# A change to a kernel

A Trainium2 kernel in raw Bass. Each change is traced through the code before it is run; then its result is given, and at the end why.

## The inputs

From the reference program:

~~~python
kernel_name = 'mk_xattn_ffn_d2_seqx_r8_412e62'
~~~

The reference program's inputs, by name, type and shape:

~~~text
x: float32 [8, 128, 256]
ctx_2048: float32 [8, 128, 256]
L0_xattn_encoding: float32 [2, 1, 1, 256, 8]
L0_xattn_Wq: float32 [128, 128]
L0_xattn_bq: float32 [128]
L0_xattn_Wk: float32 [128, 128]
L0_xattn_bk: float32 [128]
L0_xattn_Wv: float32 [128, 128]
L0_xattn_bv: float32 [128]
L0_xattn_Wm: float32 [128, 128]
L0_xattn_bm: float32 [128]
L0_ffn_router_weight: float32 [16, 256]
L0_ffn_e_bias: float32 [16]
L0_ffn_w_up: float32 [16, 256, 128]
L0_ffn_w_down: float32 [16, 128, 256]
L0_ffn_shared_up: float32 [256, 512]
L0_ffn_shared_down: float32 [512, 256]
L1_xattn_Wq: float32 [256, 256]
L1_xattn_Wk: float32 [256, 256]
L1_xattn_Wv: float32 [256, 256]
L1_ffn_W: float32 [256, 256]
L1_ffn_bias: float32 [256]
L1_ffn_rw1: float32 [64, 256]
L1_ffn_rb1: float32 [64]
L1_ffn_rw2: float32 [32, 64]
L1_ffn_rb2: float32 [32]
L1_ffn_A: float32 [16, 16, 256]
L1_ffn_B: float32 [16, 256, 16]
L1_ffn_gates: float32 [16]
~~~

## The kernel

This version passes the check below. Parts that the changes do not touch are left out, as marked.

~~~python
import itertools
import math
from contextlib import ExitStack
import numpy as np
import concourse.bass as bass
from concourse import mybir
F32 = mybir.dt.float32
BF16 = mybir.dt.bfloat16
I32 = mybir.dt.int32
ALU = mybir.AluOpType
ACT = mybir.ActivationFunctionType
AX_X = mybir.AxisListType.X
P = 128
NB = 8
D = 256
HD = 8
LN_EPS = 1e-5
RMS_EPS = 1e-6
SCALE = HD ** -0.5
TERMS = 6
ROWS = 64
MAX_ROW = 46
VROW = 40
QUADS = 4
SETS = 3
PAIRS = 8
NE = 16
INTER = 128
SHARED = 512
NCH = NE + SHARED // INTER
TOK = NB * P
HALF = TOK // 2
RH = 64
# ... lines 34 to 56 left out
def build(nc, t, out):
    with ExitStack() as ctx:
        def sb(name, shape, dt=F32):
            return ctx.enter_context(nc.sbuf_tensor(name, shape, dt))
        def sem(name):
            return ctx.enter_context(nc.semaphore(name))
        psum = ctx.enter_context(nc.psum_tensor("psum", [P, 8, 512], F32))
# ... lines 64 to 70 left out
        xn = [sb(f"xn{i}", [P, D]) for i in range(2)]
# ... lines 72 to 90 left out
        vt = [sb(f"vt{i}", [P, 2, 16, VROW]) for i in range(2)]
# ... lines 92 to 102 left out
        xnT = low_flat[:, 0:2 * TOK].rearrange("p (f n) -> p f n", f=2)
# ... lines 104 to 111 left out
        before = sb("before", [P, P], BF16)
# ... lines 113 to 137 left out
        xT1 = sb("xT1", [P, 2, P])
        sq = sb("sq", [P, 2 * D])
# ... lines 140 to 152 left out
        nrb1 = sb("nrb1", [2 * RH, 2])
        eh = sb("eh", [2 * RH, HALF // 2])
        zh = sb("zh", [2 * RH, HALF // 2])
# ... lines 156 to 168 left out
        misc_full = sem("misc_full")
        misc_free = sem("misc_free")
        st_full = sem("st_full")
        exp_done = sem("exp_done")
        pv_done = sem("pv_done")
# ... lines 174 to 208 left out
        wide_done = sem("wide_done")
# ... lines 210 to 213 left out
        x_copied = sem("x_copied")
# ... lines 215 to 245 left out
        stacked_v = sem("stacked_v")
# ... lines 247 to 262 left out
        def misc(u):
            return psum[:, 4 + (u % 3 if u < A_END else u % 2), :]
# ... lines 265 to 281 left out
        def tile_w(n, t_):
            at = 2 * (n % 2) + t_
# ... lines 284 to 293 left out
        def gather_buf(b, k):
            at = (2 * b + k) * D + (2 * b + k >= NB) * (NCH - NE) * INTER
# ... lines 296 to 331 left out
        for use_ in PROLOGUE:
            PRO_AT[use_] = N_PRO
            N_PRO += banks_of(use_)
        A_AT, A_END = {}, N_PRO
        for b_ in range(NB):
# ... lines 337 to 340 left out
        def first_use(start, uses, steps, flags, b):
            if isinstance(b, int):
                return start + sum(count(uses, steps, flags, x) for x in range(b))
            per = count(uses, steps, flags, 1)
            return start + count(uses, steps, flags, 0) - per + per * b
        CHUNK = NCH // 4
        FFN_IN = 16 * (2 * 4 + 2)
        B_EARLY = 6
# ... lines 349 to 358 stand in the diff
            return B_END + C_PRO.index((kind, b)) + 1
# ... lines 360 to 408 stand in the diff
            return ((0, 1, 2, 3), (4, 5), (6, 7))[n]
        def dh_cols(n):
            return (slice(0, 2 * P), slice(0, P), slice(P, 2 * P))[n]
        def xt_bank(b):
            return psum[:, 4 + b % 2, :]
        wm_bank, lg_bank, rank_bank = psum[:, 6, 0:D], psum[:, 7, 0:NB * NE], psum[:, 6, 0:P + NE]
# ... lines 415 to 433 left out
        def take_third(eng, par, tens=slice(0, 2)):
# ... lines 435 to 588 left out
        def _(pe):
# ... lines 590 to 676 left out
            def a_use(use, bank, u):
                kind, b = use[0:2]
                late = any(u == A_AT["v+wm", x] + 3 for x in range(NB - 1))
# ... lines 680 to 700 left out
            for b in range(NB):
                for spot in range(2 * PAIRS):
                    step = spot // 2
# ... lines 704 to 715 left out
            def transposes(blocks, bank):
                for n, blk in enumerate(blocks):
                    last = nc.tensor.transpose(bank[:, n * P:(n + 1) * P], blk, eye[:])
                last.then_inc(misc_full, 1)
# ... lines 720 to 815 left out
            for n in range(2 * N_SHARED):
# ... lines 817 to 819 left out
                if n in (3, 4):
# ... lines 821 to 827 stand in the diff
            def d_use(kind, n, bank):
                if kind == "dxT":
                    pe.wait_ge(xn_ready, 3 * NB + n + 1)
                    transposes([d_xn(n)[:, f * P:(f + 1) * P] for f in range(2)], bank)
# ... lines 832 to 838 stand in the diff
                            last = nc.tensor.matmul(bank[RH * (i % 2):RH * (i % 2) + RH, at:at + P], w1[:, f, :],
                                                    xnT[:, f, b * P:(b + 1) * P], start=(f == 0), stop=(f == 1))
                    last.then_inc(misc_full, 1)
                else:
                    pe.wait_ge(silu_done, 1 + 2 * n)
                    for j in range(4):
# ... lines 845 to 864 stand in the diff
                elif kind == "qT":
                    transposes([qkn[:, 0, f * P:(f + 1) * P] for f in range(2)], bank)
                elif kind == "v":
# ... lines 868 to 870 left out
                    last.then_inc(misc_full, 1)
# ... lines 872 to 874 left out
            def scores_c(b, k):
                par = b % SETS
                pe.wait_ge(exp_done, NB * PAIRS + b * C_STEPS + k)
                if k == 0:
                    for half in range(2):
                        pe.wait_ge(keys_c[par][half], 16 * (b // SETS + 1))
                        if b:
# ... lines 882 to 889 stand in the diff
                            at, rows = 2 * pp + ch, slice(ROWS * s, ROWS * s + ROWS)
                            last = nc.tensor.matmul(exp_buf(k)[:, s, at * P:(at + 1) * P],
# ... lines 892 to 895 left out
            def pv_c(b, par, k):
                pe.wait_ge(exp_done, NB * PAIRS + b * C_STEPS + k + 2)
                if k % 2 == 0:
                    pe.wait_ge(pv_free, NB + 2 * b + k // 2 + 1)
                v = vt[par][:].rearrange("m a h r -> m (a h) r")
                for pp in range(2):
                    for j in range(4):
                        h = 4 * pp + j
                        at = 4 * (j % 2) + 2 * pp + j // 2
                        g = 2 * (k % 2) + pp
                        last = nc.tensor.matmul(pv_bank(k // 2)[32 * j:32 * j + 32, g * P:(g + 1) * P],
                                                v[:, 8 * k + h, 8:40], prob[k % 2][:, at * P:(at + 1) * P],
                                                start=True, stop=True)
                last.then_inc(pv_done, 1)
# ... lines 910 to 959 left out
            def place_queries(part, made):
                pe.wait_ge(made, NB + 1)
                for g, kp in itertools.product(range(4), range(2)):
                    rows = slice(32 * g, 32 * g + 32)
                    last = nc.tensor.matmul(psum[:, 4 + g, kp * D:(kp + 1) * D],
                                            place[rows, part, 16 * kp:16 * kp + 16, :].rearrange("c l t -> c (l t)"),
                                            parts[0][rows, 0, part, :], start=(part == 0 and kp == 0), stop=(part == 2),
                                            skip_group_check=True)
# ... lines 968 to 974 stand in the diff
            pe.wait_ge(relu_done, 3 * N_SHARED)
            pro_use("xT", 1)
            pro_use("q", 1)
            pe.wait_ge(misc_free, pro_gone("q", 0))
            pe.wait_ge(y_out, TILE_PAIRS)
            pro_use("qT", 0)
# ... lines 981 to 983 left out
            place_queries(1, mid_done)
# ... lines 985 to 1031 stand in the diff
                if b >= 2:
                    pe.wait_ge(wt_done, b - 1)
                    pe.wait_ge(result, min(b - 1, N_RAW))
# ... lines 1035 to 1039 left out
            def delta(b):
                pe.wait_ge(wt_done, b + 1)
                for f in range(2):
# ... lines 1043 to 1071 stand in the diff
                    flip_wxa(b + 1)
                delta(b)
        @block.scalar
        def _(act):
            def exps(b, k):
                act.wait_ge(st_full, b * PAIRS + k + 1)
                nc.scalar.activation(prob[(b * PAIRS + k) % 3][:], exp_buf(k).rearrange("p a n -> p (a n)"), ACT.Exp,
                                     scale=SCALE).then_inc(exp_done, 1)
            def first_parts(b):
# ... lines 1081 to 1083 left out
                nc.scalar.copy(parts[b % 2][:, :, 0, :], qk[:]).then_inc(hi_done, 1)
            def second_parts(b):
                act.wait_ge(rest_done, b + 1)
                nc.scalar.copy(parts[b % 2][:, :, 1, :], qk_rest[:]).then_inc(mid_done, 1)
            def take_values(b):
                u = A_AT["v+wm", b - 1]
                act.wait_ge(misc_full, u + 1)
                if b >= 2:
                    act.wait_ge(pv_done, QUADS * (b - 1))
# ... lines 1093 to 1126 left out
            def activate(c, g):
# ... lines 1128 to 1130 left out
                nc.scalar.activation(rel[n % 2][:, 0:width], psum[:, n % 2, 0:width], ACT.Relu).then_inc(relu_done, 1)
# ... lines 1132 to 1140 left out
            nc.scalar.activation(sc[:], sc[:], ACT.Exp, scale=-1.0).then_inc(sig_ready, 1)
            def square_keys(p):
                act.wait_ge(k_full, p + 1)
                nc.scalar.activation(k_squares(p), psum[:, p, :], ACT.Square).then_inc(k_squared, 1)
                nc.scalar.copy(k_flat(p), psum[:, p, :]).then_inc(k_raw, 1)
# ... lines 1146 to 1151 left out
            def keys_mid(p):
                act.wait_ge(k_rest, p + 1)
                nc.scalar.copy(k_parts(p)[:, :, 1, :], qk_rest[:]).then_inc(k_mid, 1)
# ... lines 1155 to 1174 left out
            for n in range(TILE_PAIRS):
                if n + 1 < TILE_PAIRS:
                    take_weights(n + 1)
                wide = len(tiles_of(n)) * P
                act.wait_ge(u_full, n + 1)
                nc.scalar.activation(rel[n % 2][:, 0:wide], psum[:, n % 2, 0:wide], ACT.Relu).then_inc(r_done, 1)
                act.wait_ge(r_done, n + 1)
                nc.scalar.activation(act2[n % 2][:, 0:wide], rel[n % 2][:, 0:wide], ACT.Square).then_inc(s_done, 1)
# ... lines 1183 to 1191 left out
            def squares(b, full, bank):
                act.wait_ge(misc_full, full)
                nc.scalar.activation(sq[:, 0:D], bank[:, 0:D], ACT.Square).then_inc(sq_done, 1)
            def guess_roots(b):
                act.wait_ge(ss_ready, b + 1)
                nc.scalar.activation(log_s[:], ss[b % 2][:], ACT.Ln, bias=eps_v[:, b:b + 1], scale=1.0
                                     ).then_inc(log_done, 1)
                act.wait_ge(log_done, 2 * b + 1)
                nc.scalar.activation(guess[b % 2][:, 0, :], log_s[:], ACT.Exp, bias=lead[:], scale=-0.5
                                     ).then_inc(log_done, 1)
                act.wait_ge(log_done, 2 * b + 2)
                nc.scalar.activation(guess[b % 2][:, 1, :], guess[b % 2][:, 0, :], ACT.Square).then_inc(guessed, 1)
            def first_parts_c(full, bank, par, gone):
                act.wait_ge(misc_full, full)
                if gone == 0:
                    act.wait_ge(placed, 4)
                elif gone is not None:
                    act.wait_ge(parts_c[par], gone * 48)
                nc.scalar.copy(parts[par][:, 0, 0, :], bank[:, 0:D]).then_inc(hi_done, 1)
# ... lines 1211 to 1216 stand in the diff
                               ).then_inc(stacked_a, 1)
            def pro_split(b):
                act.wait_ge(parts_out[b], parts_count(NB - 2 + b))
                first_parts_c(pro_full("qT", b), pro_bank("qT", b), b, None)
                second_parts_c(pro_gone("qT", b), b)
            squares(0, pro_full("q", 0), pro_bank("q", 0))
            guess_roots(0)
            squares(1, pro_full("q", 1), pro_bank("q", 1))
            pro_split(0)
            guess_roots(1)
# ... lines 1227 to 1248 stand in the diff
                nc.scalar.activation(ln_log[:, blocks], ln_v[:, blocks], ACT.Ln).then_inc(ln_step, 1)
                act.wait_ge(ln_step, 3 * j + 1)
                nc.scalar.activation(ln_g[:, 0, blocks], ln_log[:, blocks], ACT.Exp, bias=lead[:], scale=-0.5
                                     ).then_inc(ln_step, 1)
                act.wait_ge(ln_step, 3 * j + 2)
                nc.scalar.activation(ln_g[:, 1, blocks], ln_g[:, 0, blocks], ACT.Square).then_inc(ln_step, 1)
# ... lines 1255 to 1309 stand in the diff
            take_wxa(1)
            gap_exp(1)
# ... lines 1312 to 1314 left out
        def _(pool):
            steps = Steps(pool, pool_step)
            def rotate(ready):
                pool.wait_ge(misc_free, ready)
# ... lines 1319 to 1325 left out
            def negate(ready, half):
                pool.wait_ge(misc_free, ready)
# ... lines 1328 to 1335 left out
            nc.gpsimd.memset(vt[1][:], 0.0).then_inc(init, 1)
# ... lines 1337 to 1366 left out
            for b in range(NB):
# ... lines 1368 to 1371 left out
                if b + 3 < NB:
                    rotate(A_AT["k", b + 3] + 1)
                    rest(b + 3, (b + 3) % 2)
                    if b + 4 < NB:
                        pool.wait_ge(misc_free, PRO_AT["q", 2] + 1 if b == 0 else A_AT["q", b + 2] + 1)
# ... lines 1377 to 1426 left out
            for b in range(NB):
                pool.wait_ge(xn_ready, 3 * NB + b + 1)
# ... lines 1429 to 1435 stand in the diff
        def _(dve):
            steps = Steps(dve, dve_step)
            def rsqrt(o, var, scale, eps, n, work=None):
                v, a = work or (rs_v[:, 0:n], rs_a[:, 0:n])
                steps.then(nc.vector.tensor_scalar(v, var, scale * ROOT_GAIN ** 2,
# ... lines 1441 to 1474 left out
            def factors(ten, bank):
# ... lines 1476 to 1479 left out
                last.then_inc(misc_free, 1)
# ... lines 1481 to 1483 left out
            def row_max(pair, s, bank):
                half, p4 = pair // 4, pair % 4
                nc.vector.tensor_reduce(mx[:, half, :, 4 * s + p4:4 * s + p4 + 1],
                                        bank.rearrange("n (b m) -> n b m", b=2), AX_X, ALU.max).then_inc(misc_free, 1)
            def take_maxT(half, bank):
                nc.vector.tensor_copy(mT[:, half, :], bank.bitcast(BF16)[0:24, 0:D]).then_inc(misc_free, 1)
# ... lines 1490 to 1493 left out
            def flip(b):
                dve.wait_ge(pv_done, b * QUADS + QUADS)
# ... lines 1496 to 1713 left out
            def take_turned(n):
                dve.wait_ge(t_full, n + 1)
                nc.vector.tensor_copy(tile_xT(n), psum[:, 6 + n % 2, :]).then_inc(t_done, 1)
            def take_tile_y(n):
# ... lines 1718 to 1720 left out
                nc.vector.tensor_copy(used(tile_y(n), n), used(psum[:, 2 + n % 2, :], n)).then_inc(y_out, 1)
            def add_experts(first, n):
                for b in range(first, first + n):
                    dve.wait_ge(gathered[b], 32)
                for k in range(2):
                    for b in range(first, first + n):
                        last = nc.vector.scalar_tensor_tensor(
                            out=xall[:, b, :], in0=gather_buf(b, k), scalar=weight[:, k, b:b + 1], in1=xall[:, b, :],
                            op0=ALU.mult, op1=ALU.add)
                    steps.then(last)
            def attend_norm(first, n, added=False):
                if not added:
                    add_experts(first, n)
                steps.then(bn_stats_of(first, n))
                for b in range(first, first + n):
                    last = nc.vector.bn_aggr(mv[:, b, :], stats[:, b, :])
                steps.then(last)
                steps.then(nc.vector.tensor_scalar(eps_v[:, first:first + n], mv[:, first:first + n, 1],
                                                   HD * RMS_EPS, HD * RMS_EPS * LN_EPS, ALU.mult, ALU.add))
            def center(b, par):
                nc.vector.tensor_scalar(xn[par][:], xall[:, b, :], mv[:, b, 0:1], None, ALU.subtract
                                        ).then_inc(xn_ready, 1)
# ... lines 1743 to 1748 left out
            def scale_keys(p):
                dve.wait_ge(k_raw, p + 1)
                nc.vector.tensor_tensor(heads(k_flat(p)), heads(k_flat(p)), rope_ab[:, 0, 0, 64 * p:64 * p + 64
                                        ].unsqueeze(2).broadcast_to((P, 64, HD)), ALU.mult).then_inc(k_scaled, 1)
# ... lines 1753 to 1762 left out
            def scale_queries(b, bank):
# ... lines 1764 to 1769 left out
                nc.vector.tensor_tensor(heads(qkn[:, 0]), heads(bank[:, 0:D]),
                                        rs[:].unsqueeze(2).broadcast_to((P, 32, HD)), ALU.mult).then_inc(misc_free, 1)
            def c_use(kind, par, bank, b):
                if kind == "xT":
                    nc.vector.tensor_copy(xT1[:], bank[:, 0:D].rearrange("p (f n) -> p f n", f=2)
# ... lines 1775 to 1785 stand in the diff
                    dve.wait_ge(lo_done, NB + b)
                    if b == 0:
                        dve.wait_ge(k_lo, CTX_PAIRS)
                    nc.vector.tensor_tensor(qk_rest[:, 0, :], bank[:, 0:D], parts[par][:, 0, 0, :], ALU.subtract
                                            ).then_inc(misc_free, 1)
                elif kind == "v":
                    nc.vector.tensor_copy(vt[par][:].rearrange("m a h r -> m (a h) r")[:, :, 8:16],
                                          bank[:, 0:D].rearrange("m (h d) -> m h d", d=HD)).then_inc(misc_free, 1)
                else:
                    nc.vector.tensor_tensor(rows_of(b), bank[:, 0:D], rows_of(b), ALU.add).then_inc(misc_free, 1)
            def divide_c(b, i):
                dve.wait_ge(pv_done, NB * QUADS + b * C_STEPS + 2 * (i + 1))
# ... lines 1798 to 1807 left out
            def c_pro(use):
                dve.wait_ge(misc_full, pro_full(*use))
                c_use(use[0], use[1] % 2, pro_bank(*use), use[1])
            def stack_placed(g):
                dve.wait_ge(placed, g + 1)
                nc.vector.tensor_copy(qstk[0][:, 2 * g:2 * g + 2, :].rearrange("p k n -> p (k n)"), psum[:, 4 + g, :]
                                      ).then_inc(stacked_v, 1)
# ... lines 1815 to 1836 left out
            attend_norm(1, 1)
            center(1, 1)
            sum_squares(0)
            c_pro(("xT", 1))
            scale_queries(0, pro_bank("q", 0))
# ... lines 1842 to 1859 stand in the diff
                for b in range(first, first + n):
                    last = nc.vector.bn_aggr(mv[:, b, :], stats[:, b, :])
                steps.then(last)
                nc.vector.tensor_scalar(ln_v[:, blocks], mv[:, blocks, 1], float(HD), HD * LN_EPS, ALU.mult, ALU.add
                                        ).then_inc(ln_ready, 1)
            def ln_roots(j, first, n):
                blocks = slice(first, first + n)
                dve.wait_ge(ln_step, 3 * j + 3)
                steps.then(nc.vector.tensor_tensor(rs_a[:, blocks], ln_v[:, blocks], ln_g[:, 1, blocks], ALU.mult))
                steps.then(nc.vector.scalar_tensor_tensor(out=rstd[:, blocks], in0=rs_a[:, blocks], scalar=3 * HD / KAPPA,
# ... lines 1870 to 1896 stand in the diff
                nc.vector.tensor_tensor(top_i[:, 0:4], top[1][:, 0:4], top[0][:, 0:4], ALU.subtract
                                        ).then_inc(gap_done, 1)
            def weights_of(c):
                h0, h1 = hot[0][:, 0:4, :], hot[1][:, 0:4, :]
                dve.wait_ge(egap_done, c + 1)
                steps.then(nc.vector.tensor_scalar(top[0][:, 0:4], top_i[:, 0:4], 1.0, None, ALU.add))
                steps.then(nc.vector.reciprocal(top[0][:, 0:4], top[0][:, 0:4]))
                steps.then(nc.vector.tensor_tensor(top[1][:, 0:4], top_i[:, 0:4], top[0][:, 0:4], ALU.mult))
# ... lines 1905 to 1965 stand in the diff
                nc.vector.tensor_tensor(wxa[b % 4][:].rearrange("p (e r) -> p e r", e=NE),
                                        src[:, D:2 * D].rearrange("p (e r) -> p e r", e=NE),
                                        spread(comb[:, b, :], NE, D // NE), ALU.mult).then_inc(wxa_done, 1)
            def finish(b):
# ... lines 1970 to 1996 stand in the diff
    half, p4, s, d = np.meshgrid(np.arange(2), np.arange(4), np.arange(2), np.arange(HD), indexing="ij")
# ... lines 1998 to 2000 left out
    k_, s_, d_ = np.meshgrid(np.arange(PAIRS), np.arange(2), np.arange(HD), indexing="ij")
# ... lines 2002 to 2032 left out
    for s_ in range(2):
# ... lines 2034 to 2052 left out
~~~

## The check

Each version is built for the chip and then run in the instruction-level simulator with its race detector on. The run must end, and the outputs must be finite and agree with the reference within bounds. A version can fail by a data race, a semaphore race, a deadlock, NaN or inf, wrong values, a read of memory that it has not written, or a refusal by the build. The simulator fills memory that was never written with NaN and refuses most reads of bytes that still belong to an earlier tile.

## Change 1, to the kernel above

~~~diff
--- before.py
+++ after.py
@@ -349,10 +349,9 @@
         N_SHARED = NCH - NE
         SHARED_OF = ((0, 4), (4, 2), (6, 2))
         B_END = A_END
-        C_PRO = [("v", 0), ("xT", 0), ("q", 0), ("xT", 1), ("q", 1), ("qT", 0), ("qT", 1), ("xT", 2), ("q", 2)]
-        C_GONE = [("v", 0), ("xT", 0), ("xT", 1), ("q", 0), ("qT", 0), ("q", 1), ("qT", 1), ("xT", 2), ("q", 2)]
-        C_BANK = {("v", 0): 4, ("xT", 0): 5, ("q", 0): 6, ("xT", 1): 0, ("q", 1): 1, ("qT", 0): 2, ("xT", 2): 3,
-                  ("qT", 1): 2, ("q", 2): 4 + (B_END + 8) % 2}
+        C_PRO = [("v", 0), ("xT", 0), ("q", 0), ("xT", 1), ("q", 1), ("qT", 0), ("qT", 1)]
+        C_GONE = [("v", 0), ("xT", 0), ("xT", 1), ("q", 0), ("qT", 0), ("q", 1), ("qT", 1)]
+        C_BANK = {("v", 0): 4, ("xT", 0): 5, ("q", 0): 6, ("xT", 1): 0, ("q", 1): 1, ("qT", 0): 2, ("qT", 1): 2}
         def pro_bank(kind, b):
             return psum[:, C_BANK[kind, b], :]
         def pro_full(kind, b):
@@ -360,49 +359,45 @@
         def pro_gone(kind, b):
             return B_END + C_GONE.index((kind, b)) + 1
         C_STEPS = 4
-        AHEAD = {"v": 1, "o": -1, "xT": 3, "q": 3, "qT": 2}
-        D_EARLY = {(5, 5): ("dxT", 0), (5, 7): ("dxT", 1), (6, 1): ("dxT", 2), (6, 3): ("wide", 0), (6, 5): ("dxT", 3),
-                   (6, 7): ("dh", 0), (7, 1): ("wide", 1), (7, 3): ("dlg", 0), (7, 5): ("wide", 2)}
-        def c_uses(spot, o, m, t, pqk, late):
-            u = [("v",)] if m and spot == 0 else []
-            u += [("qT",)] if t and spot == 3 else []
-            u += [("o",)] if o and spot == 4 else []
-            u += [("xT",)] if pqk and spot == 5 else []
-            u += [("q",)] if pqk and spot == 7 else []
-            u += [D_EARLY[late, spot]] if (late, spot) in D_EARLY else []
-            return u
-        def c_flags(b):
-            return b > 0, b < NB - 1, b < NB - 2, b < NB - 3, b * (b > 4)
-        def c_index(flags, use):
-            return [x for spot in range(2 * C_STEPS) for x in c_uses(spot, *flags)].index(use)
         C_FIRST = B_END + len(C_PRO)
-        def c_base(b):
-            return first_use(C_FIRST, c_uses, C_STEPS, c_flags, b)
-        D_USES = [("dxT", 4), ("dxT", 5), ("dxT", 6), ("o",), ("dh", 1), ("dxT", 7), ("dh", 2), ("dlg", 1), ("wide", 7)]
-        LATE = [(s_, *use_) for s_ in (5, 6, 7) for spot_ in range(2 * C_STEPS) for use_ in c_uses(spot_, *c_flags(s_))]
-        LATE += [(NB, *use_) for use_ in D_USES]
-        C_LATE = c_base(5)
-        def slot_of(*use):
-            return next(key for key in LATE if key[1:] == use)
-        def late_full(key):
-            return C_LATE + LATE.index(key) + 1
-        def late_bank(key):
-            return misc(C_LATE + LATE.index(key))
-        def by_act(key):
-            return key[1] in ("dxT", "wide")
-        def gone_v(key):
-            assert not by_act(key)
-            return C_LATE + len([x for x in LATE[:LATE.index(key) + 1] if not by_act(x)])
-        def gone_a(key):
-            assert by_act(key)
-            return len([x for x in LATE[:LATE.index(key) + 1] if by_act(x)])
+        D_EARLY = {(5, 7): [("dxT", 0), ("dxT", 1)], (6, 1): [("dxT", 2), ("dxT", 3)], (6, 3): [("wide", 0)],
+                   (6, 5): [("dh", 0)], (7, 1): [("dlg", 0)], (7, 3): [("wide", 1)], (7, 5): [("dxT", 4), ("dxT", 5)],
+                   (7, 7): [("wide", 2)]}
+        def c_uses(b, spot):
+            u = [("v", b + 1)] if spot == 0 and b + 1 < NB else []
+            if b == 0:
+                u += {1: [("xT", 2)], 3: [("q", 2)], 6: [("qT", 2)]}.get(spot, [])
+            u += [("qT", b + 2)] if spot == 3 and 0 < b < NB - 2 else []
+            u += [("o", b - 1)] if spot == 4 and b else []
+            u += [("xT", b + 3)] if spot == 5 and b + 3 < NB else []
+            u += [("q", b + 3)] if spot == 7 and b + 3 < NB else []
+            return u + D_EARLY.get((b, spot), [])
+        D_USES = [("o", 7), ("dxT", 6), ("dh", 1), ("dxT", 7), ("dh", 2), ("dlg", 1), ("wide", 7)]
+        USES = [use_ for b_ in range(NB) for spot_ in range(2 * C_STEPS) for use_ in c_uses(b_, spot_)] + D_USES
+        def full(*use):
+            return C_FIRST + USES.index(use) + 1
+        def bank_of(*use):
+            return misc(C_FIRST + USES.index(use))
+        def by_act(use):
+            return use[0] in ("dxT", "wide") and use != ("v", 1)
+        def gone_v(*use):
+            assert not by_act(use)
+            return C_FIRST + len([x for x in USES[:USES.index(use) + 1] if not by_act(x)])
+        def gone_a(*use):
+            assert by_act(use)
+            return len([x for x in USES[:USES.index(use) + 1] if by_act(x)])
+        def wait_gone(engine, use):
+            if by_act(use):
+                engine.wait_ge(x_copied, gone_a(*use))
+            else:
+                engine.wait_ge(misc_free, gone_v(*use))
         def d_xn(b):
-            return sq[:, (b - 6) * D:(b - 5) * D] if b >= 6 else xn[b % 2][:]
+            return sq[:, (b % 2) * D:(b % 2 + 1) * D] if b % 4 >= 2 else xn[b % 2][:]
         N_RAW = 3
         def raw(b):
             return prob[2][:, b * 2 * D:(b + 1) * 2 * D] if b < 2 else f32_of(qstk[2])[:, 0:2 * D]
         def wide_bank(b):
-            return late_bank((NB, "wide", 7)) if b == 7 else psum[:, b - N_RAW, :]
+            return bank_of("wide", 7) if b == 7 else psum[:, b - N_RAW, :]
         def delta_bank(b):
             return psum[:, 6 + b % 2, D:2 * D] if b < N_RAW else wide_bank(b)[:, 0:D]
         def dh_blocks(n):
@@ -821,7 +816,7 @@
                     pe.wait_ge(owner_ready, 1)
                     experts.extend(counted(mybir.EngineType.PE, 16 * (n - 3), min(16 * (n - 2), TILES)))
             def products_wide(b, bank):
-                pe.wait_ge(x_copied, gone_a(slot_of("dxT", b)))
+                pe.wait_ge(x_copied, gone_a("dxT", b))
                 for f in range(2):
                     last = nc.tensor.matmul(bank, xnT[:, f, b * P:(b + 1) * P], wd[:, f, :], start=(f == 0), stop=(f == 1))
                 return last
@@ -832,7 +827,7 @@
                 elif kind == "wide":
                     products_wide(n, bank).then_inc(misc_full, 1)
                 elif kind == "dh":
-                    pe.wait_ge(x_copied, gone_a(slot_of("dxT", dh_blocks(n)[-1])))
+                    pe.wait_ge(x_copied, gone_a("dxT", dh_blocks(n)[-1]))
                     for i, b in enumerate(dh_blocks(n)):
                         at = dh_cols(n).start + i // 2 * P
                         for f in range(2):
@@ -845,20 +840,21 @@
                         last = nc.tensor.matmul(bank[:, j * NE:(j + 1) * NE], eh[:, (j // 2) * P:(j // 2 + 1) * P],
                                                 w2[:, j % 2, :], start=True, stop=True)
                     last.then_inc(misc_full, 1)
-            def wait_bank(key):
-                i = LATE.index(key)
+            def wait_bank(use):
+                i = USES.index(use)
                 if i < 2:
-                    pe.wait_ge(misc_free, C_LATE + i - 1)
-                elif by_act(LATE[i - 2]):
-                    pe.wait_ge(x_copied, gone_a(LATE[i - 2]))
+                    pe.wait_ge(misc_free, C_FIRST + i - 1)
                 else:
-                    pe.wait_ge(misc_free, gone_v(LATE[i - 2]))
-            def c_use(kind, b, par, bank, x_taken):
+                    wait_gone(pe, USES[i - 2])
+            def c_use(kind, b, bank):
                 if kind == "xT":
                     pe.wait_ge(xn_ready, 2 * NB + b + 1)
-                    transposes([xn[par][:, f * P:(f + 1) * P] for f in range(2)], bank)
+                    transposes([xn[b % 2][:, f * P:(f + 1) * P] for f in range(2)], bank)
                 elif kind == "q":
-                    pe.wait_ge(misc_free, x_taken)
+                    if b < 2:
+                        pe.wait_ge(misc_free, pro_gone("xT", b))
+                    else:
+                        wait_gone(pe, ("xT", b))
                     for f in range(2):
                         last = nc.tensor.matmul(bank[:, 0:D], xT1[:, f, :], wc[:, f, 0:D], start=(f == 0), stop=(f == 1))
                     last.then_inc(misc_full, 1)
@@ -882,8 +878,9 @@
                             pe.wait_ge(queries_c[par][half], 16 * ((b + SETS - 1) // SETS))
                 if b == 0 and k < 2:
                     pe.wait_ge(stacked_a, k + 1)
-                    pe.wait_ge(stacked_v, k + 1)
-                    pe.wait_ge(misc_free, pro_gone("q", 1) if k == 0 else pro_gone("xT", 2))
+                    pe.wait_ge(misc_free, pro_gone("q", 1) if k == 0 else pro_gone("qT", 1))
+                if b == 0 and k % 2:
+                    pe.wait_ge(stacked_v, k // 2 + 1)
                 for pp in range(2):
                     for ch in range(2):
                         for s in range(2):
@@ -968,7 +965,7 @@
                     if part == 2 and kp == 1:
                         last.then_inc(placed, 1)
             def pro_use(kind, b):
-                c_use(kind, b, b % 2, pro_bank(kind, b), pro_gone("xT", b))
+                c_use(kind, b, pro_bank(kind, b))
             pro_use("v", 0)
             pro_use("xT", 0)
             pro_use("q", 0)
@@ -985,47 +982,22 @@
             place_queries(2, lo_done)
             pe.wait_ge(misc_free, pro_gone("q", 1))
             pro_use("qT", 1)
-            pro_use("xT", 2)
             pe.wait_ge(r_done, TILE_PAIRS)
             scores_c(0, 0)
-            pro_use("q", 2)
-            def slot_c(b0, i, shape):
-                b = b0 + 2 * i
-                o, m, t2, pqk, late = flags = c_flags(shape)
-                n = 0
+            def ring(*use):
+                wait_bank(use)
+                (d_use if use[0] in ("dxT", "wide", "dh", "dlg") else c_use)(*use, bank_of(*use))
+            for b in range(NB):
                 for spot in range(2 * C_STEPS):
                     step = spot // 2
                     if spot % 2:
-                        pv_c(b, b0 % 2, step)
+                        pv_c(b, b % 2, step)
                     elif step < C_STEPS - 1:
                         scores_c(b, step + 1)
-                    elif m:
+                    elif b + 1 < NB:
                         scores_c(b + 1, 0)
-                    for kind, *what in c_uses(spot, *flags):
-                        u = c_base(b) + n
-                        if late:
-                            key = (b, kind, *what)
-                            wait_bank(key)
-                            if what:
-                                d_use(kind, what[0], late_bank(key))
-                            else:
-                                c_use(kind, b + AHEAD[kind], 0, late_bank(key), 0)
-                            continue
-                        pe.wait_ge(misc_free, u - 1)
-                        c_use(kind, b + AHEAD[kind], (b0 + AHEAD[kind]) % 2, misc(c_base(b0) + n), u)
-                        n += 1
-            slot_c(0, 0, 0)
-            for b in range(1, 5):
-                slot_c(b, 0, 1)
-            for b in (5, 6, 7):
-                slot_c(b, 0, b)
-            def ring(*use):
-                key = (NB, *use)
-                wait_bank(key)
-                if use[0] == "o":
-                    c_use("o", NB - 1, 1, late_bank(key), 0)
-                else:
-                    d_use(*use, late_bank(key))
+                    for use in c_uses(b, spot):
+                        ring(*use)
             def wide(b):
                 products_wide(b, wide_bank(b)).then_inc(wide_done, 1)
             def flip_wxa(b):
@@ -1043,29 +1015,27 @@
                     last = nc.tensor.matmul(delta_bank(b), wxaT[b % 2][:, f, :], wb[:, f, :],
                                             start=(f == 0 and b < N_RAW), stop=(f == 1), skip_group_check=True)
                 last.then_inc(delta_done, 1)
-            ring("dxT", 4)
-            ring("dxT", 5)
-            ring("dxT", 6)
-            ring("o")
+            ring("o", 7)
             pe.wait_ge(exp_done, NB * (PAIRS + C_STEPS) + 1)
             wide(3)
+            ring("dxT", 6)
             ring("dh", 1)
-            wide(4)
             ring("dxT", 7)
             ring("dh", 2)
-            wide(5)
+            wide(4)
             ring("dlg", 1)
             pe.wait_ge(pv_free, 3 * NB + 2)
             flip_wxa(0)
             flip_wxa(1)
             delta(0)
             delta(1)
+            wide(5)
             wide(6)
             flip_wxa(2)
             flip_wxa(3)
             delta(2)
+            delta(3)
             ring("wide", 7)
-            delta(3)
             flip_wxa(4)
             for b in range(4, NB):
                 if b + 1 < NB:
@@ -1211,6 +1181,14 @@
             def second_parts_c(gone, par):
                 act.wait_ge(misc_free, gone)
                 nc.scalar.copy(parts[par][:, 0, 1, :], qk_rest[:, 0, :]).then_inc(mid_done, 1)
+            def take_xT_c(b):
+                act.wait_ge(misc_full, full("xT", b))
+                nc.scalar.copy(xT1[:], bank_of("xT", b)[:, 0:D].rearrange("p (f n) -> p f n", f=2)).then_inc(x_copied, 1)
+            def take_v_c(b):
+                act.wait_ge(misc_full, full("v", b))
+                act.wait_ge(pv_done, NB * QUADS + (b - 1) * C_STEPS)
+                nc.scalar.copy(vt[b % 2][:].rearrange("m a h r -> m (a h) r")[:, :, 8:16],
+                               bank_of("v", b)[:, 0:D].rearrange("m (h d) -> m h d", d=HD)).then_inc(x_copied, 1)
             def stack_placed(g):
                 act.wait_ge(placed, g + 1)
                 nc.scalar.copy(qstk[0][:, 2 * g:2 * g + 2, :].rearrange("p k n -> p (k n)"), psum[:, 4 + g, :]
@@ -1227,22 +1205,17 @@
             for g in (0, 2):
                 stack_placed(g)
             pro_split(1)
-            squares(2, pro_full("q", 2), pro_bank("q", 2))
-            guess_roots(2)
             def silu_exp(n):
-                key = slot_of("dh", n)
-                act.wait_ge(misc_full, late_full(key))
-                nc.scalar.activation(eh[:, dh_cols(n)], late_bank(key)[:, dh_cols(n)], ACT.Exp, bias=nrb1[:, 1:2], scale=-1.0
+                act.wait_ge(misc_full, full("dh", n))
+                nc.scalar.activation(eh[:, dh_cols(n)], bank_of("dh", n)[:, dh_cols(n)], ACT.Exp, bias=nrb1[:, 1:2], scale=-1.0
                                      ).then_inc(eh_done, 1)
             def take_dxT(b):
-                key = slot_of("dxT", b)
-                act.wait_ge(misc_full, late_full(key))
-                nc.scalar.copy(xnT[:, :, b * P:(b + 1) * P], late_bank(key)[:, 0:D].rearrange("p (f n) -> p f n", f=2)
+                act.wait_ge(misc_full, full("dxT", b))
+                nc.scalar.copy(xnT[:, :, b * P:(b + 1) * P], bank_of("dxT", b)[:, 0:D].rearrange("p (f n) -> p f n", f=2)
                                ).then_inc(x_copied, 1)
             def take_wide(b):
-                key = slot_of("wide", b)
-                act.wait_ge(misc_full, late_full(key))
-                nc.scalar.copy(raw(b), late_bank(key)).then_inc(x_copied, 1)
+                act.wait_ge(misc_full, full("wide", b))
+                nc.scalar.copy(raw(b), bank_of("wide", b)).then_inc(x_copied, 1)
             def guess_ln(j, first, n):
                 blocks = slice(first, first + n)
                 act.wait_ge(ln_ready, j + 1)
@@ -1255,55 +1228,64 @@
             def gap_exp(c):
                 act.wait_ge(gap_done, c + 1)
                 nc.scalar.activation(top_i[:, 0:4], top_i[:, 0:4], ACT.Exp).then_inc(egap_done, 1)
-            def slot_c(b0, i, shape):
-                b = b0 + 2 * i
-                o, m, t2, pqk, late = flags = c_flags(shape)
+            for b in range(NB):
                 for k in range(C_STEPS):
                     act.wait_ge(st_full, NB * PAIRS + b * C_STEPS + k + 1)
                     nc.scalar.activation(prob[k % 2][:], exp_buf(k).rearrange("p a n -> p (a n)"), ACT.Exp,
                                          scale=SCALE).then_inc(exp_done, 1)
-                    if shape == 5 and k == 3:
-                        guess_ln(0, 0, 4)
-                        take_dxT(0)
-                    if shape == 6 and k == 0:
-                        take_dxT(1)
-                    if shape == 6 and k == 1:
-                        take_dxT(2)
-                    if shape == 6 and k == 2:
-                        take_wide(0)
-                    if shape == 6 and k == 3:
-                        take_dxT(3)
-                    if shape == 7 and k == 0:
-                        silu_exp(0)
-                    if shape == 7 and k == 1:
-                        take_wide(1)
-                    if shape == 7 and k == 3:
-                        take_wide(2)
-                        gap_exp(0)
-                    if t2 and k == 0 and shape:
-                        squares(b + 2, c_base(b), misc(c_base(b0) - 1))
-                        guess_roots(b + 2)
-                    if t2 and k == 2:
-                        n = c_index(flags, ("qT",))
-                        first_parts_c(c_base(b) + n + 1, misc(c_base(b0) + n), b0 % 2, (b0 + 1) // 2)
-                    if t2 and k == 3:
-                        second_parts_c(c_base(b) + c_index(flags, ("qT",)) + 1, b0 % 2)
-            slot_c(0, 0, 0)
-            for b in range(1, 5):
-                slot_c(b, 0, 1)
-            for b in (5, 6, 7):
-                slot_c(b, 0, b)
+                    if k == 0:
+                        if b == 1:
+                            second_parts_c(gone_v("qT", 2), 0)
+                        if 0 < b < NB - 2:
+                            squares(b + 2, full("q", b + 2), bank_of("q", b + 2))
+                            guess_roots(b + 2)
+                        if b == 6:
+                            take_dxT(0)
+                            take_dxT(1)
+                        if b == 7:
+                            guess_ln(1, 4, 2)
+                    if k == 1:
+                        if b + 1 < NB and by_act(("v", b + 1)):
+                            take_v_c(b + 1)
+                        if b == 6:
+                            take_dxT(2)
+                            take_dxT(3)
+                        if b == 0 and by_act(("xT", 2)):
+                            take_xT_c(2)
+                    if k == 2:
+                        if b == 0:
+                            squares(2, full("q", 2), bank_of("q", 2))
+                            guess_roots(2)
+                        if b == 5:
+                            guess_ln(0, 0, 4)
+                        if 0 < b < NB - 2:
+                            first_parts_c(full("qT", b + 2), bank_of("qT", b + 2), b % 2, (b + 1) // 2)
+                        if b >= 6:
+                            take_wide(b - 6)
+                    if k == 3:
+                        if b == 0:
+                            first_parts_c(full("qT", 2), bank_of("qT", 2), 0, 0)
+                        elif b < NB - 2:
+                            second_parts_c(gone_v("qT", b + 2), b % 2)
+                        if b + 3 < NB and by_act(("xT", b + 3)):
+                            take_xT_c(b + 3)
+                        if b == 6:
+                            silu_exp(0)
+                        if b == 7:
+                            take_dxT(4)
+                            take_dxT(5)
+                            gap_exp(0)
+                            take_wide(2)
             def take_wxa(b):
                 act.wait_ge(wt_full, b + 1)
                 if b >= 2:
                     act.wait_ge(delta_done, b - 1)
                 nc.scalar.copy(wxaT[b % 2][:], psum[:, 6 + b % 2, 0:D].rearrange("p (f n) -> p f n", f=2)
                                ).then_inc(wt_done, 1)
-            guess_ln(1, 4, 3)
-            for b in range(4, 7):
-                take_dxT(b)
+            guess_ln(2, 6, 1)
+            guess_ln(3, 7, 1)
+            take_dxT(6)
             silu_exp(1)
-            guess_ln(2, 7, 1)
             take_dxT(7)
             silu_exp(2)
             take_wxa(0)
@@ -1429,7 +1411,7 @@
                 last = nc.gpsimd.tensor_tensor(xall[:, b, :], xall[:, b, :], rows[:, 4 * NE:4 * NE + D], ALU.add)
                 if b < N_RAW:
                     steps.then(last)
-                    pool.wait_ge(x_copied, gone_a(slot_of("wide", b)))
+                    pool.wait_ge(x_copied, gone_a("wide", b))
                     last = nc.gpsimd.tensor_tensor(xall[:, b, :], xall[:, b, :], raw(b)[:, 0:D], ALU.add)
                 last.then_inc(based, 1)
         @block.vector
@@ -1775,11 +1757,12 @@
                                           ).then_inc(misc_free, 1)
                 elif kind == "q":
                     sum_squares(b)
-                    if b == 2:
-                        attend_norm(3, 1)
-                    elif 3 <= b < 7:
+                    if b < 7:
                         attend_norm(b + 1, 1)
                         center(b + 1, (b + 1) % 2)
+                    else:
+                        dve.wait_ge(misc_free, gone_v("o", 3))
+                        ln_stats(0, 4)
                     scale_queries(b, bank)
                 elif kind == "qT":
                     dve.wait_ge(hi_done, NB + b + 1)
@@ -1842,18 +1825,16 @@
             add_shared(2)
             sum_squares(1)
             c_pro(("qT", 0))
+            add_experts(2, 1)
             scale_queries(1, pro_bank("q", 1))
-            add_experts(2, 1)
-            c_pro(("qT", 1))
             for g in (1, 3):
                 stack_placed(g)
+            c_pro(("qT", 1))
             attend_norm(2, 1, added=True)
             center(2, 0)
-            c_pro(("xT", 2))
-            c_pro(("q", 2))
-            def late_wait(key):
-                dve.wait_ge(misc_full, late_full(key))
-                return late_bank(key)
+            def filled(*use):
+                dve.wait_ge(misc_full, full(*use))
+                return bank_of(*use)
             def ln_stats(first, n):
                 blocks = slice(first, first + n)
                 steps.then(bn_stats_of(first, n))
@@ -1870,27 +1851,26 @@
                                                           in1=ln_g[:, 0, blocks], op0=ALU.subtract, op1=ALU.mult,
                                                           reverse0=True))
             def ln_normalize(b):
-                if 2 <= b < 6:
-                    dve.wait_ge(misc_full, late_full(slot_of("dxT", b - 2)))
+                if b >= 4:
+                    dve.wait_ge(misc_full, full("dxT", b - 4))
                 nc.vector.tensor_scalar(d_xn(b), xall[:, b, :], mv[:, b, 0:1], rstd[:, b:b + 1], ALU.subtract, ALU.mult
                                         ).then_inc(xn_ready, 1)
             def silu(n):
-                key, at = slot_of("dh", n), dh_cols(n)
+                at = dh_cols(n)
                 dve.wait_ge(eh_done, n + 1)
-                nc.vector.tensor_scalar(zh[:, at], late_bank(key)[:, at], nrb1[:, 0:1], None, ALU.add
+                nc.vector.tensor_scalar(zh[:, at], bank_of("dh", n)[:, at], nrb1[:, 0:1], None, ALU.add
                                         ).then_inc(misc_free, 1)
                 steps.then(nc.vector.tensor_scalar(eh[:, at], eh[:, at], 1.0, None, ALU.add))
                 steps.then(nc.vector.reciprocal(eh[:, at], eh[:, at]))
                 nc.vector.tensor_tensor(eh[:, at], eh[:, at], zh[:, at], ALU.mult).then_inc(silu_done, 1)
             def picks(n):
-                key = slot_of("dlg", n)
-                bank = late_wait(key)
+                bank = filled("dlg", n)
                 lg = sel_s[:, 0:4, :]
                 h0, h1 = hot[0][:, 0:4, :], hot[1][:, 0:4, :]
                 row = rows[:, NE:2 * NE].unsqueeze(1).broadcast_to((P, 4, NE))
                 nc.vector.tensor_tensor(lg, bank[:, 0:4 * NE].rearrange("p (b e) -> p b e", e=NE), row, ALU.add
                                         ).then_inc(misc_free, 1)
-                dve.wait_ge(misc_free, gone_v(key))
+                dve.wait_ge(misc_free, gone_v("dlg", n))
                 pick(h0, top[0][:, 0:4], lg, 4, NE)
                 drop(lg, h0)
                 pick(h1, top[1][:, 0:4], lg, 4, NE)
@@ -1905,61 +1885,41 @@
                 steps.then(nc.vector.tensor_tensor(h0, h0, spread(top[0][:, 0:4], 4, NE), ALU.mult))
                 steps.then(nc.vector.tensor_tensor(h1, h1, spread(top[1][:, 0:4], 4, NE), ALU.mult))
                 steps.then(nc.vector.tensor_tensor(comb[:, 4 * c:4 * c + 4, :], h0, h1, ALU.add))
-            def slot_c(b0, i, shape):
-                b = b0 + 2 * i
-                o, m, t2, pqk, late = flags = c_flags(shape)
-                if pqk and not b:
-                    center(b + 3, (b0 + 1) % 2)
-                n = 0
+            for b in range(NB):
                 for spot in range(2 * C_STEPS):
                     if spot in (3, 7):
                         divide_c(b, spot // 7)
-                    for kind, *what in c_uses(spot, *flags):
-                        if late:
-                            key = (b, kind, *what)
-                            if kind == "dh":
-                                pass
-                            elif kind == "dlg":
-                                picks(0)
-                            elif not by_act(key):
-                                if kind == "v":
-                                    dve.wait_ge(pv_done, NB * QUADS + b * C_STEPS)
-                                c_use(kind, (b0 + AHEAD[kind]) % 2, late_wait(key), b + AHEAD[kind])
-                            continue
-                        dve.wait_ge(misc_full, c_base(b) + n + 1)
-                        if kind == "v" and shape:
-                            dve.wait_ge(pv_done, NB * QUADS + b * C_STEPS)
-                        c_use(kind, (b0 + AHEAD[kind]) % 2, misc(c_base(b0) + n), b + AHEAD[kind])
-                        n += 1
-                    if shape == 5 and spot == 0:
-                        ln_stats(0, 4)
-                    if shape == 5 and spot == 4:
+                    if b == 5 and spot == 3:
                         ln_roots(0, 0, 4)
                         ln_normalize(0)
                         ln_normalize(1)
-                    if shape == 6 and spot == 0:
+                    if b == 7 and spot == 0:
+                        ln_roots(1, 4, 2)
+                        ln_normalize(4)
+                        ln_normalize(5)
+                    if b == 7 and spot == 3:
+                        weights_of(0)
+                    for kind, n in c_uses(b, spot):
+                        if by_act((kind, n)) or kind == "dh":
+                            continue
+                        if kind == "dlg":
+                            picks(n)
+                            continue
+                        if kind == "v" and b:
+                            dve.wait_ge(pv_done, NB * QUADS + b * C_STEPS)
+                        c_use(kind, n % 2, filled(kind, n), n)
+                    if b == 5 and spot == 4:
                         ln_normalize(2)
-                    if shape == 6 and spot == 2:
                         ln_normalize(3)
-                    if shape == 7 and spot == 1:
+                    if b == 6 and spot == 4:
                         silu(0)
-                    if shape == 7 and spot == 4:
-                        dve.wait_ge(misc_free, gone_v((7, "o")))
-                        ln_stats(4, 3)
-                        weights_of(0)
-                        ln_roots(1, 4, 3)
-                        for next_ in range(4, 7):
-                            ln_normalize(next_)
-            slot_c(0, 0, 0)
-            for b in range(1, 5):
-                slot_c(b, 0, 1)
-            for b in (5, 6, 7):
-                slot_c(b, 0, b)
+                        dve.wait_ge(misc_free, gone_v("o", 5))
+                        ln_stats(4, 2)
             def weigh(b):
                 if b >= N_RAW:
-                    dve.wait_ge(wide_done, b - N_RAW + 1) if b < 7 else dve.wait_ge(misc_full, late_full((NB, "wide", 7)))
+                    dve.wait_ge(wide_done, b - N_RAW + 1) if b < 7 else dve.wait_ge(misc_full, full("wide", 7))
                 else:
-                    dve.wait_ge(x_copied, gone_a(slot_of("wide", b)))
+                    dve.wait_ge(x_copied, gone_a("wide", b))
                 if b >= 4:
                     dve.wait_ge(wt_full, b - 3)
                 src = raw(b) if b < N_RAW else wide_bank(b)
@@ -1970,27 +1930,30 @@
                 dve.wait_ge(delta_done, b + 1)
                 dve.wait_ge(based, b + 1)
                 nc.vector.tensor_tensor(xall[:, b, :], delta_bank(b), xall[:, b, :], ALU.add).then_inc(result, 1)
-            weigh(0)
-            c_use("o", 1, late_wait((NB, "o")), NB - 1)
-            dve.wait_ge(misc_free, gone_v((NB, "o")))
+            dve.wait_ge(misc_free, gone_v("o", 6))
+            ln_stats(6, 1)
+            c_use("o", 1, filled("o", 7), 7)
+            dve.wait_ge(misc_free, gone_v("o", 7))
             ln_stats(7, 1)
-            weigh(1)
-            weigh(2)
-            ln_roots(2, 7, 1)
+            ln_roots(2, 6, 1)
+            ln_normalize(6)
+            ln_roots(3, 7, 1)
             ln_normalize(7)
             silu(1)
             silu(2)
-            weigh(3)
+            weigh(0)
+            weigh(1)
             picks(1)
             finish(0)
             finish(1)
             weights_of(1)
-            weigh(4)
+            for b in range(2, 6):
+                weigh(b)
             finish(2)
-            weigh(5)
             weigh(6)
+            finish(3)
             weigh(7)
-            for b in range(3, NB):
+            for b in range(4, NB):
                 finish(b)
 def layouts(inp):
     a = {k: np.asarray(v) for k, v in inp.items()}
~~~

### Trace

1. Hunks in order.
- Constants: C_PRO loses ("xT",2) and ("q",2); C_BANK likewise. AHEAD, LATE and slot_of give way to one list USES with full, bank_of, gone_v, gone_a and wait_gone. D_EARLY is re-timed. d_xn picks sq for b%4>=2.
- PE: products_wide and dh waits are renamed; wait_bank is indexed in USES; c_use waits change; scores_c waits stacked_v at odd k; the prologue is shorter; one loop calls ring; the tail is reordered.
- ACT: take_xT_c and take_v_c are added; squares(2) and guess_roots(2) move into the loop; takes, guess_ln, silu_exp and gap_exp are re-timed.
- Pool: one wait is renamed.
- DVE: c_use "q" absorbs center and ln_stats(0,4); prologue order changes; ln_stats is split 4,2,1,1; weights_of(0), silu(0) and normalizes are re-timed; the tail is reordered.

2. USES written out.
- b=0: v1, xT2, q2, xT3, qT2, q3.
- b=1: v2, qT3, o0, xT4, q4. b=2 to 4 repeat this, ending with v5, qT6, o3, xT7, q7.
- b=5: v6, qT7, o4, dxT0, dxT1.
- b=6: v7, dxT2, dxT3, wide0, o5, dh0.
- b=7: dlg0, wide1, o6, dxT4, dxT5, wide2.
- Tail: o7, dxT6, dh1, dxT7, dh2, dlg1, wide7.
`by_act` is true only for dxT and wide, so take_v_c and take_xT_c never run and DVE takes every v and xT. The DVE loop does that, so the counts agree.

3. Prologue to loop. Does scores_c(0,k) read qstk[0] before it is stacked? Group g fills chunks 2g and 2g+1. ACT stacks g=0,2 and DVE g=1,3. k=0 waits stacked_a 1; k=1 waits stacked_a 2 and `stacked_v, k // 2 + 1` = 1; k=3 waits stacked_v 2. If step k reads group k, as the names suggest (the slice line is partly left out), each is covered: k=2 by the wait at k=1. Scores at k=1 wait `pro_gone("qT", 1)`, which frees bank 2. v1 goes out after scores_c(0,1), so placed banks 4 and 5 have been read.

4. b=0 chain. q2 goes out at spot 3. DVE at spot 3 runs c_use q2, whose sum_squares needs ACT squares(2), at k=2. exp(0,2) needs scores_c(0,2), issued at spot 2. This moves. center(3,1) comes inside q2, before xT3 at PE spot 5 needs xn_ready 2*NB+4. xn[1] was last read by transpose xT1, older than q2 on PE. qT2 is taken by ACT at k=3, and its second part at b=1, k=0, after DVE's misc_free for qT2. q3's squares come later in that ACT slot. No cycle.

5. b=5. DVE at spot 3 waits ln_step 3 in ln_roots(0,0,4). ACT runs guess_ln(0,0,4) at k=2, before first_parts_c of qT7. ln_ready 1 came from q7 at b=4 spot 7. exp(5,2) needs scores at spot 2, ahead of qT7, o4, dxT0 and dxT1 on PE. dxT0 and dxT1 wait qT7 and o4 respectively. DVE reaches o4 at spot 4 with no wait on a dxT. This closes through `wait_gone(pe, USES[i - 2])`.

6. b=6. v7 waits for the copy of dxT0, which ACT makes at k=0 after exp(6,0), whose scores went out at b=5 spot 6. dxT2 waits dxT1, dxT3 waits v7, wide0 waits dxT2, o5 waits dxT3, dh0 waits wide0 (ACT k=2). DVE at spot 4 does o5, then silu(0), which waits eh_done from ACT at k=3. scores_c(6,3) is PE spot 4 and dh0 PE spot 5. pv_c(6,2) ahead of dh0 needs only an older divide. No cycle.

7. b=7, DVE side. Spot 0: ln_roots(1,4,2) waits ACT guess_ln(1,4,2) at k=0, available from ln_stats(4,2) in b=6. Spot 1: picks(0) gives gap_done 1. Spot 3: divide_c(7,0), then
`if b == 7 and spot == 3: weights_of(0)`,
placed before the c_uses loop. weights_of starts with `dve.wait_ge(egap_done, c + 1)`, so egap_done >= 1. Who supplies that? The printed incrementer is gap_exp, and gap_exp(0) is issued once.

8. b=7, ACT side. gap_exp(0) stands at k=3:
`take_dxT(4)`, `take_dxT(5)`, `gap_exp(0)`, `take_wide(2)`.
The ACT queue is strict FIFO and take_dxT(5) opens with `act.wait_ge(misc_full, full("dxT", 5))`. So gap_exp(0) follows the PE transpose of dxT5.

9. b=7, PE side. dxT4 and dxT5 go out at spot 5. For dxT4, USES[i-2] is wide1, copied by ACT at k=2: fine. For dxT5 the neighbours are o6, dxT4, dxT5, so USES[i-2] is ("o",6). That is not by_act, so wait_gone gives `engine.wait_ge(misc_free, gone_v("o", 6))`. Is o6 already taken? It is in c_uses(7,4), so DVE takes it at spot 4, after spot 3's weights_of(0).

10. The cycle: DVE weights_of(0) waits egap_done 1; ACT gap_exp(0) sits behind take_dxT(5); that waits for PE's dxT5; PE waits for misc_free to count o6; DVE would count o6 only after weights_of(0). Could misc_free reach the value otherwise? gone_v counts each DVE use once: the seven prologue uses, then each v, xT, q, qT, o, dh and dlg. Up to dlg0 the count is exactly gone_v("o",6)-1. Pool adds nothing to misc_free in printed lines. Could egap_done start above 0? The before version used the same threshold c+1 with gap_exp(0) as first supplier; its weights_of(0) stood at spot 4 after o, which avoided this cycle. So nothing printed breaks it.

11. Remaining places. d_xn(2) and d_xn(3) write sq at b=5 spot 4, after sum_squares(7) and long after squares(7). d_xn(4), d_xn(5) wait dxT0, dxT1, and d_xn(6), d_xn(7) wait dxT2, dxT3. The new ACT copies from PSUM to SBUF are legal. The tail is never reached. No earlier race appears in the printed lines.

12. Weighing: the cycle in block 7 does not depend on timing, since each link is an in-order queue or an exact count. The forecast is that the run stops with DVE, ACT and PE waiting on each other near dxT5. An unseen earlier race is the only rival.

Verdict before the run: it deadlocks (chance of passing: 3 in 100).

### Result

The version deadlocked.

~~~text
DeadlockException: Deadlock detected!
simulate(): machine quiescent with 29 timeline(s) still parked — deadlock:
  core 0 I-3470: parked on SemWait { wait: SyncWait { sync_type: semaphore, id: 111, ant_name: Some("misc_free"), wait_mode: sem_ge_imm, wait_value: Some(211), wait_reg: None }, receive_overhead_ns: 12 }
  core 0 I-402: parked on SemWait { wait: SyncWait { sync_type: semaphore, id: 179, ant_name: Some("result"), wait_mode: sem_ge_imm, wait_value: Some(1), wait_reg: None }, receive_overhead_ns: 0 }
  core 0 I-4526: parked on SemWait { wait: SyncWait { sync_type: semaphore, id: 110, ant_name: Some("misc_full"), wait_mode: sem_ge_imm, wait_value: Some(219), wait_reg: None }, receive_overhead_ns: 8 }
[cut]
~~~

## Trying a fix

Step 10 found this cycle. With steps 2 and 9, 219 on misc_full fits ACT at full("dxT", 5) and 211 on misc_free fits PE at gone_v("o", 6): C_FIRST is 177 in both. The result wait is downstream; the list is cut. DVE must take o6 before weights_of(0).

~~~diff
--- before.py
+++ after.py
@@ -1898,6 +1898,4 @@
                         ln_normalize(4)
                         ln_normalize(5)
-                    if b == 7 and spot == 3:
-                        weights_of(0)
                     for kind, n in c_uses(b, spot):
                         if by_act((kind, n)) or kind == "dh":
@@ -1912,4 +1910,6 @@
                         ln_normalize(2)
                         ln_normalize(3)
+                    if b == 7 and spot == 4:
+                        weights_of(0)
                     if b == 6 and spot == 4:
                         silu(0)
~~~

DVE now counts o6 before it waits for egap_done, so PE can issue dxT5, ACT can copy it and gap_exp(0) follows. Neither o6 nor divide_c(7, 0) needs the weights, and weigh(0) still comes later. No semaphore count changes. The reordered tail has not been reached yet; its printed chains of flips, deltas and finishes close on paper, but a race there or in left-out lines remains possible. Chance of passing: 88 in 100.

The patched version passed the check.

The pass confirms that the cycle is gone and that the reordered tail ends cleanly in the simulator; the patched version was not run on a chip. The patch cures the fault and gives up only the place of `weights_of(0)` ahead of o6. "DVE must take o6 before weights_of(0)" is too strong: by the code, moving `gap_exp(0)` ahead of `take_dxT(4)` would also open the cycle, which no run tested.

## Why change 1 failed

The rule comes from the Trainium skill's PSUM and hang pages: the Scalar and Vector queues are strict FIFO, and an unsatisfiable set of semaphore waits hangs. A chip would hang too. Before the change, `weights_of(0)` stood at spot 4 after the o use, so Vector had freed that bank before it waited for `gap_exp(0)`. The change also put `take_dxT(5)` ahead of `gap_exp(0)` on Scalar; the old code had only `take_wide(2)` there in that step, whose bank wait was for dlg0. The cycle needs both moves.

The trace in hindsight. Steps 7 to 10 decided it and hold. Step 6 says that pv_c(6,2) needs only an older divide, but pv_c also waits on `exp_done`; Scalar issues that exponential before `silu_exp(0)`, so the step's finding of no cycle stands. Step 3's cover of the k=2 read rested on a left-out slice; the pass of the patched version shows no fault there in the simulator. The messages do not show Vector's wait, so that link is read from the code.

To carry over. When a consumer's wait is moved earlier on one queue, or other work is put ahead of its supplier, follow each supplier that the wait needs through everything ahead of it on the supplier's queue. Include bank-reuse waits such as `USES[i - 2]`, and check that none needs work the consumer's queue does later.
